# A change to a kernel

A Trainium2 kernel in raw Bass. Each change is traced through the code before it is run; then its result is given, and at the end why.

## The inputs

From the reference program:

~~~python
kernel_name = 'mk_flamingo_gated_d2_seqx_r8_1964a2'
~~~

The reference program's inputs, by name, type and shape:

~~~text
x: float32 [4, 256, 256]
ctx_2048: float32 [4, 256, 256]
g_xattn: float32 [2]
g_ffn: float32 [2]
L0_ffn_w_router: float32 [256, 16]
L0_ffn_we1: float32 [16, 256, 128]
L0_ffn_we3: float32 [16, 256, 128]
L0_ffn_we2: float32 [16, 128, 256]
L0_ffn_ws1: float32 [256, 512]
L0_ffn_ws3: float32 [256, 512]
L0_ffn_ws2: float32 [512, 256]
L1_xattn_wq: float32 [256, 256]
L1_xattn_bq: float32 [256]
L1_xattn_wkv: float32 [512, 256]
L1_xattn_bkv: float32 [512]
L1_xattn_wp: float32 [256, 256]
L1_xattn_bp: float32 [256]
L1_ffn_router_w: float32 [8, 256]
L1_ffn_gate_up_proj: float32 [8, 256, 1024]
L1_ffn_down_proj: float32 [8, 512, 256]
L1_ffn_shared_gate_w: float32 [256, 512]
L1_ffn_shared_up_w: float32 [256, 512]
L1_ffn_shared_down_w: float32 [512, 256]
~~~

## The kernel

This version passes the check below. Parts that the changes do not touch are left out, as marked.

~~~python
from contextlib import ExitStack
import numpy as np
import concourse.bass as bass
from concourse import mybir
ALU = mybir.AluOpType
ACT = mybir.ActivationFunctionType
AX = mybir.AxisListType
F32 = mybir.dt.float32
BF16 = mybir.dt.bfloat16
F16 = mybir.dt.float16
I32 = mybir.dt.int32
U32 = mybir.dt.uint32
# ... lines 13 to 26 left out
def program(nc, x, ctx_2048, g_xattn, g_ffn, w_router0, we1, we3, we2, ws1, ws3, ws2,
            wq, bq, wkv, bkv, wp, bp, router1, gate_up, down, sgate, sup, sdown, out):
    B, S, _ = x.shape
    T = B * S
    C = T // P
    CB = S // P
    HC = C // 2
    E0, _, H0 = we1.shape
    E1, _, F2 = gate_up.shape
    I1 = F2 // 2
    HALF = BANK
    NHALF = T // HALF
# ... lines 39 to 41 left out
    U0 = U0S + U0R
    UNITS = U0 + U1S
# ... lines 44 to 47 left out
    NT = T // P + E1 - 1
# ... lines 49 to 53 left out
    with ExitStack() as es:
# ... lines 55 to 58 left out
        ps = es.enter_context(nc.psum_tensor("ps", [P, 8, BANK], F32))
        xd = nc.dram_tensor("dispatched", [NT * P, D], F32)
        yd = nc.dram_tensor("expert_out", [NT * P, D], F32)
# ... lines 62 to 80 left out
        before = sb("before", [P, P], BF16)
# ... lines 82 to 85 left out
        rt1h = sb("rt1h", [P, KC, E1], F32R)
        rt1l = sb("rt1l", [P, KC, E1], F32R)
# ... lines 88 to 104 left out
        coef8 = sb("coef8", [P, B, CB, 2, 2])
        pr = sb("pr", [P, C, E0])
        lg = sb("lg", [P, C, E0])
# ... lines 108 to 112 left out
        tile_idx = sb("tile_idx", [P, NT])
# ... lines 114 to 116 left out
        ohb = sb("ohb", [P, C, E1], BF16)
        cnt = [sb(f"cnt{i}", [P, C, E1]) for i in range(4)]
        tl = [sb(f"tl{i}", [P, E1]) for i in range(4)]
        tcmp = sb("tcmp", [P, NT, E1])
        texp = sb("texp", [P, NT])
        texp_i = sb("texp_i", [P, NT], I32)
        slot = sb("slot", [P, C])
        slot_i = sb("slot_i", [P, C], U32)
        mx = sb("mx", [P, CB, NH])
        MS = sb("MS", [P, CB, 2, SPLIT, NH], F16)
        MT = sb("MT", [P, S], F16)
        rden = sb("rden", [P, CB, NH])
        qtmp = sb("qtmp", [P, CB, D])
# ... lines 130 to 134 left out
        WD = sb("WD", [P, E1, JI, D])
        with ExitStack() as early:
# ... lines 137 to 157 left out
            rt1 = sb("rt1", [E1, D], F32, early)
            bkv_r = sb("bkv_r", [1, 2 * D], F32, early)
            KS = [sb(f"KS{i}", [P, NH, SPLIT, DH], F16, early) for i in range(2)]
        WG = sb("WG", [P, E1, KC, F2])
# ... lines 162 to 175 left out
        with ExitStack() as early:
            QT = sb("QT", [P, HP, T], F16, early)
            PT = [sb(f"PT{i}", [P, 2, CB, S], F32, early) for i in range(2)]
# ... lines 179 to 211 left out
        s_lnst = sem("s_lnst")
# ... lines 213 to 239 left out
        s_hl = sem("s_hl")
# ... lines 241 to 261 left out
        s_oev = sem("s_oev")
# ... lines 263 to 266 left out
        s_oout = sem("s_oout")
# ... lines 268 to 270 left out
        s_x4l = sem("s_x4l")
        s_r1 = sem("s_r1")
        s_lg1 = sem("s_lg1")
        s_oh = sem("s_oh")
        s_cnt = sem("s_cnt")
        s_slot = sem("s_slot")
        s_xs = sem("s_xs")
        s_zero = sem("s_zero")
        s_scat = sem("s_scat")
        s_wg = sem("s_wg")
        s_wdl = sem("s_wdl")
        s_xt = [sem(f"s_xt{i}") for i in range(2)]
        s_xtr = sem("s_xtr")
        s_xtc = sem("s_xtc")
        s_gu = sem("s_gu")
        s_tsil = sem("s_tsil")
        s_th = sem("s_th")
        s_htr = sem("s_htr")
        s_htc = sem("s_htc")
        s_y = sem("s_y")
        s_yt = sem("s_yt")
        s_yst = [sem(f"s_yst{i}") for i in range(2)]
        s_yg = [sem(f"s_yg{i}") for i in range(C)]
# ... lines 294 to 299 stand in the diff
        def head_bank(c):
            return 6 + c % 2 if c < 3 else (7 if c < 6 else 6)
        def heads(ap, w):
            return ap[:, :, 0:NH * (DH + 1)].rearrange("p c (h d) -> p c h d", h=NH)[:, :, :, w]
        def tok(ap):
            return ap.rearrange("b (s p) d -> p (b s) d", p=P)
        ORDER = [(u, t) for u in range(U0 - 2) for t in range(NHALF)]
        ORDER += [(U0 - 2, 0), (U0 - 1, 0), (U0 - 2, 1), (U0 - 1, 1)]
        ORDER += [(U0, 0), (U0 + 1, 0), (U0, 1), (U0 + 1, 1)] + \
                 [(u, t) for u in range(U0 + 2, UNITS) for t in range(NHALF)]
        N0, NALL = NHALF * U0, NHALF * UNITS
        def split_buf(u):
            return u % 3 if u < U0 else (u - U0) % 3
        def buffer_free(u):
            if u < U0 + 3:
                return NHALF * (u - 2) if 3 <= u < U0 else 0
            return ORDER.index((u - 3, NHALF - 1)) + 1
        def unit_weights(u):
            if u < U0S:
                f = slice(u * P, (u + 1) * P)
                return (ws1[:, f], ws3[:, f], ws2[f, :])
            u -= U0S
            if u < U0R:
# ... lines 323 to 328 left out
        def _(sp):
# ... lines 330 to 355 left out
            sp.dma_start(xd.ap().rearrange("(t p) d -> p t d", p=P),
                         zero[:].unsqueeze(1).to_broadcast([P, NT, D])).then_inc(s_zero, 16)
            for u in range(2, U0):
# ... lines 359 to 369 left out
            for u in range(U0, U0 + 2):
                load_unit(u)
            for u in range(U0 + 2, UNITS):
# ... lines 373 to 375 left out
            sp.wait_ge(s_pv, B * HP)
            for e in range(E1):
# ... lines 378 to 384 left out
            sp.wait_ge(s_dn, ORDER.index((U0 + 2, 1)) + 1)
            load_tile(0)
            load_tile(1)
            for i in range(2, NT):
# ... lines 389 to 391 left out
            store_tile(NT - 2)
            store_tile(NT - 1)
# ... lines 394 to 398 left out
        def _(pool):
# ... lines 400 to 414 left out
            nc.gpsimd.iota(tile_idx[:], pattern=[[1, NT]], base=0, channel_multiplier=0,
                           allow_small_or_imprecise_dtypes=True).then_inc(s_const2, 1)
            for h in range(2):
                c = slice(h * HC, (h + 1) * HC)
# ... lines 419 to 428 left out
            def split_weights(u):
                pool.wait_ge(s_whi, u + 1)
                w = split_buf(u)
                nc.gpsimd.tensor_tensor(wlo[w][:], wraw[u % 2][:], whi[w][:].bitcast(F32),
                                        ALU.subtract).then_inc(s_wlo, 1)
            def low_hidden(n):
                i = n % 2
                pool.wait_ge(s_hh, n + 1)
                nc.gpsimd.tensor_tensor(hL[i][:], hF[i][:], hH[i][:].bitcast(F32), ALU.subtract).then_inc(s_hl, 1)
            split_weights(0)
            split_weights(1)
            for i, (lo, full, hi) in enumerate(((WKL, WKVT, WKH), (bkvl, bkv_r, bkvh), (CXL, CXT, CXH))):
                pool.wait_ge(s_kvh, i + 1)
                nc.gpsimd.tensor_tensor(lo[:], full[:], hi[:].bitcast(F32), ALU.subtract).then_inc(s_kvl, 1)
            pool.wait_ge(s_const2, 6)
            nc.gpsimd.affine_select(out=before[:], in_=ones_b[:], compare_op=ALU.is_gt, fill=0.0, base=0,
                                    pattern=[[1, P]], channel_multiplier=-1).then_inc(s_const2, 1)
            nnewt = [0]
            def newton(n, lo, hi):
                def chain(ins):
                    nnewt[0] += 1
                    ins.then_inc(s_newt, 1)
                    pool.wait_ge(s_newt, nnewt[0])
                v, t, r = ve[:, lo:hi], nt[:, lo:hi], rstd[:, lo:hi]
                pool.wait_ge(s_seed, n)
                for _ in range(3):
                    chain(nc.gpsimd.tensor_tensor(t, r, r, ALU.mult))
                    chain(nc.gpsimd.tensor_tensor(t, t, v, ALU.mult))
                    chain(nc.gpsimd.tensor_scalar(t, t, -0.5, 1.5, ALU.mult, ALU.add))
                    chain(nc.gpsimd.tensor_tensor(r, r, t, ALU.mult))
# ... lines 459 to 465 stand in the diff
                if n % NHALF and 1 <= u < 5:
                    select_heads(u - 1)
                if n == N0 - 2:
                    newton(1, 0, HC)
            def query_bias(c):
                pool.wait_ge(s_qscale, c + 1)
                nc.gpsimd.tensor_tensor(W3[:, c, :], W3[:, c, :], bq_b[:], ALU.add).then_inc(s_qbias, 1)
            def query_low(c):
                pool.wait_ge(s_qhi, c + 1)
                qv = W3[:, c, :].rearrange("p (h d) -> p h d", h=NH)
# ... lines 476 to 482 stand in the diff
            for c in range(C):
                query_low(c)
                if c + 2 < C:
                    query_bias(c + 2)
            pool.wait_ge(s_x3q, 2)
# ... lines 488 to 500 stand in the diff
            pool.wait_ge(s_zero, 16)
            for c in range(C):
                pool.wait_ge(s_xs, c + 1)
                nc.gpsimd.indirect_dma_start(out=xd.ap(), out_offset=bass.IndirectOffsetOnAxis(ap=slot_i[:, c:c + 1], axis=0),
                                             in_=XN[:, c, :], in_offset=None).then_inc(s_scat, 16)
            for i in range(2):
                pool.wait_ge(s_yst[i], 16 * ((NT + 1 - i) // 2))
            for c in range(C):
                nc.gpsimd.indirect_dma_start(out=XN[:, c, :], out_offset=None, in_=yd.ap(),
                                             in_offset=bass.IndirectOffsetOnAxis(ap=slot_i[:, c:c + 1], axis=0))\
                    .then_inc(s_yg[c], 16)
        @block.scalar
        def _(act):
            def copy_out(name, k, dst, src_of, dt=F32):
                j = JOB[name] + k
                act.wait_ge(s_tr, j + 1)
                bank = ps[:, 6 + j % 2, :]
                if dt is not F32:
                    bank = bank.bitcast(dt)
                nc.scalar.copy(dst, src_of(bank)).then_inc(s_trc, 1)
            def kc_view(n):
                return lambda b: b[:, 0:KC * n].rearrange("p (k n) -> p k n", k=KC)
            def norm_half(n, chunks):
                act.wait_ge(s_lnst, n)
# ... lines 525 to 539 left out
            norm_half(1, range(HC, C))
# ... lines 541 to 544 left out
            copy_out("router1", 0, rt1h[:], kc_view(E1))
            act.wait_ge(ld["rt0"], 16)
            nc.scalar.copy(rt0h[:], rt0[:]).then_inc(s_rth, 1)
            def split_weights(u):
                act.wait_ge(s_wld[u % 2], 48 * (u // 2 + 1))
                if buffer_free(u):
                    act.wait_ge(s_dn, buffer_free(u))
                nc.scalar.copy(whi[split_buf(u)][:], wraw[u % 2][:]).then_inc(s_whi, 1)
            split_weights(0)
            split_weights(1)
# ... lines 555 to 579 left out
            norm_half(2, range(HC, C))
# ... lines 581 to 584 left out
            def side0(u):
                if u == 0:
                    act.wait_ge(s_lsub, 1)
                    nc.scalar.activation(pr[:], lg[:], ACT.Exp).then_inc(s_lexp, 1)
# ... lines 589 to 608 left out
            for n in range(N0):
# ... lines 610 to 612 left out
                if n % NHALF == 0 and u + 2 < U0:
                    split_weights(u + 2)
# ... lines 615 to 628 left out
            norm_half(3, range(HC))
            copy_out("xn3_q", 0, QXT[:, :, 0:HALF], kc_view(HALF), BF16)
            norm_half(4, range(HC, C))
# ... lines 632 to 650 left out
            def tail(b, part):
                cols = slice(b * S, (b + 1) * S)
                if part == 0:
                    act.wait_ge(s_otr, b + 1)
                    nc.scalar.copy(QXT[:, :, cols], kc_view(S)(ps[:, 7, :].bitcast(BF16))).then_inc(s_ot, 1)
                if part == 1:
                    act.wait_ge(s_lnst, 5 + b)
                    for c in range(b * CB, (b + 1) * CB):
                        ins = nc.scalar.activation(XN[:, c, :], X[:, c, :], ACT.Identity, bias=nmr[:, c:c + 1],
                                                   scale=rstd[:, c:c + 1])
                    ins.then_inc(s_xn4, 1)
                if part == 2:
                    act.wait_ge(s_x4tr, b + 1)
                    nc.scalar.copy(XH[:, :, cols], kc_view(S)(ps[:, 6, :])).then_inc(s_x4h, 1)
            row_maxima(0)
            for b in range(B):
                for r in range(HP):
                    n = b * HP + r
                    if r == 5:
                        sums_out(b, 0)
                    act.wait_ge(s_st, n + 1)
                    if n >= 2:
                        act.wait_ge(s_pv, n - 1)
                    nc.scalar.activation(PT[n % 2][:].rearrange("p a m n -> p a (m n)"),
                                         ps[:, 2 + 2 * (n % 2):4 + 2 * (n % 2), :], ACT.Exp).then_inc(s_exp, 1)
                    if b == 0 and r in HEADS_AT:
# ... lines 677 to 693 stand in the diff
            split_weights(U0 + 2)
            hidden_silu(N0 + 1)
            tail(B - 1, 1)
            tail(B - 1, 2)
            hidden_high(N0 + 1)
            act.wait_ge(s_lsub, 2)
            nc.scalar.activation(score[:], red[:], ACT.Exp, scale=-1.0).then_inc(s_lexp, 1)
            for n in range(N0 + 2, NALL):
                hidden_silu(n)
                hidden_high(n)
                if n == N0 + 3:
                    split_weights(U0 + 3)
            def tile_in(i):
                act.wait_ge(s_xtr, i + 1)
                if i >= 2:
                    act.wait_ge(s_gu, i - 1)
                nc.scalar.copy(xtT[i % 2][:], ps[:, 7, 0:D]
                               .rearrange("p (k n) -> p k n", k=KC)).then_inc(s_xtc, 1)
            tile_in(0)
            for i in range(NT):
                if i + 1 < NT:
                    tile_in(i + 1)
                act.wait_ge(s_gu, i + 1)
# ... lines 717 to 724 left out
        def _(dve):
# ... lines 726 to 749 left out
            def norm_stats(lo, hi):
                for c in range(lo, hi):
                    ins = nc.vector.bn_stats(stats[:, c, :], X[:, c, :])
                step(ins)
                for c in range(lo, hi):
                    ins = nc.vector.bn_aggr(mv[:, c, :], stats[:, c, :])
                step(ins)
                v, t, r = ve[:, lo:hi], nt[:, lo:hi], rstd[:, lo:hi]
                step(nc.vector.tensor_scalar(v, mv[:, lo:hi, 1], 1e-5, None, ALU.add))
                step(nc.vector.tensor_scalar(t.bitcast(I32), v.bitcast(I32), 1, None, ALU.logical_shift_right))
                step(nc.vector.tensor_scalar(r.bitcast(I32), t.bitcast(I32), -1.0, RSQRT_SEED, ALU.mult, ALU.add))
                for _ in range(3):
                    step(nc.vector.scalar_tensor_tensor(t, r, -0.5, r, ALU.mult, ALU.mult))
                    step(nc.vector.tensor_tensor(t, t, v, ALU.mult))
                    step(nc.vector.scalar_tensor_tensor(r, t, 1.5, r, ALU.add, ALU.mult))
                return nc.vector.scalar_tensor_tensor(nmr[:, lo:hi], mv[:, lo:hi, 0], -1.0, r, ALU.mult, ALU.mult)
            def norm_seed(lo, hi):
                for c in range(lo, hi):
                    ins = nc.vector.bn_stats(stats[:, c, :], X[:, c, :])
                step(ins)
                for c in range(lo, hi):
                    ins = nc.vector.bn_aggr(mv[:, c, :], stats[:, c, :])
                step(ins)
                v, t, r = ve[:, lo:hi], nt[:, lo:hi], rstd[:, lo:hi]
                step(nc.vector.tensor_scalar(v, mv[:, lo:hi, 1], 1e-5, None, ALU.add))
                step(nc.vector.tensor_scalar(t.bitcast(I32), v.bitcast(I32), 1, None, ALU.logical_shift_right))
                nc.vector.tensor_scalar(r.bitcast(I32), t.bitcast(I32), -1.0, RSQRT_SEED, ALU.mult, ALU.add)\
                    .then_inc(s_seed, 1)
# ... lines 778 to 782 left out
            def layernorm(n):
                norm_stats(0, C).then_inc(s_lnst, 1)
                dve.wait_ge(s_lnst, n)
                norm_chunks(0, HC).then_inc(s_xnD, 1)
# ... lines 787 to 809 left out
            for h in range(2):
                dve.wait_ge(s_cv, h + 1)
                c = slice(h * HC, (h + 1) * HC)
# ... lines 813 to 815 left out
            nc.vector.tensor_tensor(rt1l[:], ps[:, 6 + j % 2, 0:KC * E1].rearrange("p (k n) -> p k n", k=KC),
                                    rt1h[:].bitcast(F32), ALU.subtract).then_inc(s_rt1l, 1)
# ... lines 818 to 824 left out
            for h in range(2):
                c = slice(h * HC, (h + 1) * HC)
# ... lines 827 to 833 left out
            for c2 in range(CB):
                sxv = sx[:].rearrange("p (b c k) -> p b c k", c=CB, k=KC)[:, :, c2, :]
                ins = nc.vector.tensor_tensor(coef8[:, :, c2], wdeq[:].rearrange("p (b n k) -> p b n k", n=2, k=KC),
                                              sxv.unsqueeze(2).to_broadcast([P, B, 2, KC]), ALU.mult)
# ... lines 838 to 844 left out
            for c in range(C):
                dve.wait_ge(s_a0mm, c + 1)
                for k in range(KC):
                    for n in range(2):
                        xo = X[:, c, n * P:(n + 1) * P]
                        ins = nc.vector.scalar_tensor_tensor(xo, ps[:, c % 4, k * D + n * P:k * D + (n + 1) * P],
                                                             coef8[:, c // CB, c % CB, n, k:k + 1], xo,
# ... lines 852 to 872 left out
            def top_four(k):
                if k == 0:
# ... lines 875 to 879 left out
                    step(nc.vector.tensor_copy(lg[:], pr[:]))
                pick_first(lg[:], E0, red[:])
                step(nc.vector.scalar_tensor_tensor(lg[:], oh[:], -2.0, lg[:], ALU.mult, ALU.add))
                if k == TOPK0 - 1:
                    step(nc.vector.tensor_scalar(oh[:], lg[:], 0.0, None, ALU.is_lt))
# ... lines 885 to 888 left out
                                                 ALU.mult, ALU.mult))
                    step(nc.vector.tensor_tensor(cw0[:], tw[:], bc(red2[:], E0), ALU.mult))
            def combine(n):
                u, t = ORDER[n]
                dve.wait_ge(s_dn, n + 1)
                for m in range(n):
                    if ORDER[m] == (u - 1, t):
                        dve.wait_ge(s_comb, m + 1)
                for i in range(CH):
                    c = t * CH + i
                    col = i * D
                    weight = tg[:, 3:4] if u >= U0 else cs0[:] if u < U0S else cw0[:, c, u - U0S:u - U0S + 1]
                    ins = nc.vector.scalar_tensor_tensor(
                        X[:, c, :], ps[:, 4 + col // BANK, col % BANK:col % BANK + D],
                        weight, X[:, c, :], ALU.mult, ALU.add)
                ins.then_inc(s_comb, 1)
            def hidden(n):
                i = n % 2
                dve.wait_ge(s_sil, n + 1)
                if n >= 2:
                    dve.wait_ge(s_hl, n - 1)
                nc.vector.tensor_tensor(hF[i][:], sil[i][:], ps[:, 2 * i + 1, :], ALU.mult).then_inc(s_h, 1)
            def low_hidden(n):
                i = n % 2
                dve.wait_ge(s_hh, n + 1)
                if n >= 2:
                    dve.wait_ge(s_dn, n - 1)
                nc.vector.tensor_tensor(hL[i][:], hF[i][:], hH[i][:].bitcast(F32), ALU.subtract).then_inc(s_hl, 1)
            def int8_spread():
                dve.wait_ge(s_swB, 1)
                dve.wait_ge(ld["bias"], 32)
                bank = spread_bank
                nc.vector.tensor_scalar(swq_b[:], ps[:, bank, 0:D], DH ** -0.5, None, ALU.mult)
                nc.vector.tensor_scalar(swp_b[:], ps[:, bank, D:2 * D], tg[:, 1:2], None, ALU.mult)
                nc.vector.tensor_scalar(bq_b[:], bq_b[:], DH ** -0.5, None, ALU.mult)
                nc.vector.tensor_scalar(bp_b[:], bp_b[:], tg[:, 1:2], None, ALU.mult).then_inc(s_swr, 1)
            def side0(u):
                if u < TOPK0:
                    top_four(u)
                if u + 2 < C:
                    keys_low(u + 2)
                if u in (C, C + 1):
                    int8_weights(u - C)
                if u == C + 3:
                    int8_spread()
            keys_low(0)
            keys_low(1)
            step(nc.vector.tensor_scalar(cs0[:], tg[:, 2:3], 1.0 / (TOPK0 + 1.0), None, ALU.mult))
# ... lines 937 to 942 stand in the diff
                    step(nc.vector.tensor_reduce(red[:], lps, AX.X, ALU.max))
                    nc.vector.tensor_tensor(lg[:], lps, bc(red[:], E0), ALU.subtract).then_inc(s_lsub, 1)
                else:
                    combine(n - 1)
                    if n % NHALF:
                        side0(u)
                if n == N0 - 2:
                    dve.wait_ge(s_comb, n)
                    norm_seed(0, HC)
            def quant_half(h):
                c = slice(h * HC, (h + 1) * HC)
                dve.wait_ge(s_xnA, 3 + h)
                int8_scales(sx[:, c], rx[:, c], XN[:, c])
                quant_int8(QC[:, c], XN[:, c], W3[:, c], rx[:, c]).then_inc(s_x3q, 1)
            combine(N0 - 1)
            def query_scale(c):
                dve.wait_ge(s_qmm, c + 1)
                nc.vector.scalar_tensor_tensor(W3[:, c, :], ps[:, 4 + c % 2, 0:D], sx[:, c:c + 1], swq_b[:],
# ... lines 961 to 967 stand in the diff
            SR = CB * NH // 4
            def score_max(b, r):
                n = b * SR + r
                c2, q = r // (NH // 4), r % (NH // 4)
                bank = 2 * (r % 2) if b == 0 else 0
                dve.wait_ge(s_smm, n + 1)
                nc.vector.tensor_reduce(mx[:, c2, 4 * q:4 * q + 4].rearrange("p (i two) -> p two i", two=2),
                                        ps[:, bank:bank + 2, :].rearrange("p a (i m) -> p a i m", i=2),
                                        AX.X, ALU.max).then_inc(s_smax, 1)
            def max_operand(b):
                dve.wait_ge(s_smax, (b + 1) * SR)
                for c2 in range(CB):
                    for a in range(2):
                        ins = nc.vector.tensor_scalar(MS[:, c2, a, 0, :], mx[:, c2, :], -1.0, None, ALU.mult)
                step(ins)
                for c2 in range(CB):
                    for a in range(2):
                        ins = nc.vector.scalar_tensor_tensor(MS[:, c2, a, 1, :], mx[:, c2, :], -1.0,
                                                             MS[:, c2, a, 0, :], ALU.mult, ALU.subtract)
                ins.then_inc(s_ms, 1)
            def attention_out(b, g):
                dve.wait_ge(s_ovt, 2 * b + g + 1)
                o = ps[:, 6 + g, :].rearrange("p (c h d) -> p c h d", c=CB, d=32)
                hs = slice(g * HP, (g + 1) * HP)
                step(nc.vector.reciprocal(rden[:, :, hs].unsqueeze(3), o[:, :, :, DH:DH + 1]))
                for c2 in range(CB):
                    xo = XN[:, b * CB + c2, :].rearrange("p (h d) -> p h d", h=NH)[:, hs]
                    ins = nc.vector.tensor_tensor(xo, o[:, c2, :, 0:DH], bc(rden[:, c2, hs], DH), ALU.mult)
                ins.then_inc(s_oev, 1)
                dve.wait_ge(s_oev, 2 * b + g + 1)
            def tail(b, part):
                c = slice(b * CB, (b + 1) * CB)
                if part == 0:
                    int8_scales(so[:, c], ro[:, c], XN[:, c])
                if part == 1:
                    quant_int8(QC[:, c], XN[:, c], qtmp[:], ro[:, c]).then_inc(s_oq, 1)
                if part == 2:
                    dve.wait_ge(s_omm, b + 1)
                    dve.wait_ge(s_xbias, 1)
                    for c2 in range(CB):
                        cc = b * CB + c2
                        step(nc.vector.scalar_tensor_tensor(otmp[:], ps[:, 7, c2 * D:(c2 + 1) * D], so[:, cc:cc + 1],
                                                            swp_b[:], ALU.mult, ALU.mult))
                        ins = nc.vector.tensor_tensor(X[:, cc, :], X[:, cc, :], otmp[:], ALU.add)
                        if c2 == CB - 1:
                            ins.then_inc(s_oout, 1)
                        else:
                            step(ins)
                if part == 3:
                    dve.wait_ge(s_oout, b + 1)
                    norm_seed(b * CB, (b + 1) * CB)
                if part == 4:
                    dve.wait_ge(s_x4h, b + 1)
                    cols = slice(b * S, (b + 1) * S)
                    nc.vector.tensor_tensor(XL[:, :, cols], ps[:, 6, :].rearrange("p (k n) -> p k n", k=KC),
# ... lines 1023 to 1029 stand in the diff
            for c in range(HC, C):
                query_scale(c)
            for r in range(SR // 2, SR):
                score_max(0, r)
            max_operand(0)
            for b in range(B):
                for r in range(HP):
# ... lines 1037 to 1042 stand in the diff
                        tail(b - 1, 0)
                    if b and r == 2:
                        tail(b - 1, 1)
                    if b and r == 4:
                        tail(b - 1, 2)
                    if b and r == 5:
                        tail(b - 1, 3)
                    if r == 6:
# ... lines 1051 to 1065 stand in the diff
            tail(B - 1, 5)
            dve.wait_ge(s_lg1, B)
            pick_first(lg[:, :, 0:E1], E1, red[:])
            nc.vector.tensor_copy(ohb[:], oh[:, :, 0:E1]).then_inc(s_oh, 1)
            dve.wait_ge(s_oh, 1)
            nc.vector.tensor_copy(nt[:], red[:]).then_inc(s_lsub, 1)
            dve.wait_ge(s_lexp, 2)
            step(nc.vector.tensor_scalar(red2[:], score[:], 1.0, None, ALU.add))
            step(nc.vector.reciprocal(score[:], red2[:]))
            for c in range(C):
                nc.vector.tensor_scalar(XN[:, c, :], XN[:, c, :], score[:, c:c + 1], None, ALU.mult).then_inc(s_xs, 1)
            combine(N0 + 1)
            hidden(N0 + 2)
            dve.wait_ge(s_cnt, 1)
            CE = C * E1
            total = ps[:, 7, CE:2 * CE].rearrange("p (c e) -> p c e", e=E1)
            step(nc.vector.tensor_copy(cnt[0][:], total))
            step(nc.vector.tensor_copy(cnt[1][:], cnt[0][:]))
            a, d = 1, 2
            sft = 1
            while sft < C:
                nc.vector.tensor_copy(cnt[d][:, 0:sft], cnt[a][:, 0:sft])
                step(nc.vector.tensor_tensor(cnt[d][:, sft:], cnt[a][:, sft:], cnt[a][:, 0:C - sft], ALU.add))
# ... lines 1089 to 1095 left out
            while sft < E1:
                nc.vector.tensor_copy(tl[d][:, 0:sft], tl[a][:, 0:sft])
                step(nc.vector.tensor_tensor(tl[d][:, sft:], tl[a][:, sft:], tl[a][:, 0:E1 - sft], ALU.add))
                a, d, sft = d, a, 2 * sft
            tend = tl[a]
            step(nc.vector.tensor_tensor(tcmp[:], bc(tile_idx[:], E1), tend[:].unsqueeze(1).to_broadcast([P, NT, E1]),
                                         ALU.is_ge))
            step(nc.vector.tensor_reduce(texp[:], tcmp[:], AX.X, ALU.add))
            step(nc.vector.tensor_scalar(texp_i[:], texp[:], float(E1 - 1), None, ALU.min))
# ... lines 1105 to 1107 left out
            step(nc.vector.tensor_tensor(cnt[3][:], cnt[3][:], tl[3][:].unsqueeze(1).to_broadcast([P, C, E1]), ALU.add))
            step(nc.vector.tensor_tensor(cnt[3][:], cnt[3][:], ps[:, 7, 0:CE].rearrange("p (c e) -> p c e", e=E1),
                                         ALU.add))
            step(nc.vector.tensor_tensor(cnt[3][:], cnt[3][:], oh[:, :, 0:E1], ALU.mult))
            step(nc.vector.tensor_reduce(slot[:], cnt[3][:], AX.X, ALU.add))
            nc.vector.tensor_copy(slot_i[:], slot[:]).then_inc(s_slot, 1)
            for n in range(N0 + 3, NALL):
                hidden(n)
                combine(n - 1)
                low_hidden(n)
                if n == N0 + 3:
                    u = U0 + 3
# ... lines 1120 to 1136 left out
            for i in range(NT):
# ... lines 1138 to 1145 left out
        def _(pe):
# ... lines 1147 to 1204 left out
            for c in range(C):
                if c >= 4:
                    pe.wait_ge(s_a0ev, c - 3)
                for k in range(KC):
                    ins = nc.tensor.matmul(ps[:, c % 4, k * D:(k + 1) * D], QXT[:, k, c * P:(c + 1) * P],
                                           QCT[:, k, (c // CB) * S:(c // CB + 1) * S], start=True, stop=True)
# ... lines 1211 to 1215 left out
            def router(o, chunks, rh, rl, E):
                for n, c in enumerate(chunks):
                    for k in range(KC):
                        ins = three(o[:, n * E:(n + 1) * E], XH[:, k, c * P:(c + 1) * P], XL[:, k, c * P:(c + 1) * P],
                                    rh[:, k, :], rl[:, k, :], k == 0, k == KC - 1)
                return ins
# ... lines 1222 to 1242 left out
            def down_unit(n):
                (u, t), i = ORDER[n], n % 2
                w = split_buf(u)
                pe.wait_ge(s_hl, n + 1)
# ... lines 1247 to 1278 left out
            for n in range(N0):
                up(n)
                if n == 0:
                    pe.wait_ge(s_rtl, 1)
                    router(ps[:, 6, :], range(C), rt0h, rt0l, E0).then_inc(s_rt, 1)
# ... lines 1284 to 1287 left out
            down_unit(N0 - 1)
            def rows(h):
                return slice(64 * (h % 2), 64 * (h % 2) + 64)
            SR = CB * NH // 4
            def queries(k):
# ... lines 1293 to 1296 left out
                for c in range(k * HC, (k + 1) * HC):
# ... lines 1298 to 1303 left out
            def queries_turn(c):
# ... lines 1305 to 1307 left out
                if c == 6:
                    pe.wait_ge(s_oev, 1)
                transposes(ps[:, head_bank(c), :], head_pieces(QS[c % 2]), ident_h, F16).then_inc(s_qtr, 1)
            def scores(b, r):
# ... lines 1312 to 1322 left out
                if q == 0:
                    pe.wait_ge(s_qtc, b * CB + c2 + 1)
                for h in range(4 * q, 4 * q + 4):
                    ins = nc.tensor.matmul(ps[:, bank + h % 2, (h % 4 // 2) * S:(h % 4 // 2 + 1) * S],
                                           QT[rows(h), h // 2, (b * CB + c2) * P:(b * CB + c2 + 1) * P],
                                           KT[rows(h), h // 2, b * S:(b + 1) * S], start=True, stop=True)
                ins.then_inc(s_smm, 1)
            def max_rows(b):
                pe.wait_ge(s_ms, b + 1)
                transposes(ps[:, 0, :], [MS[:, c2].rearrange("p a g h -> p (a g h)") for c2 in range(CB)],
                           ident_h, F16).then_inc(s_mtr, 1)
            def scores_t(b, r):
                n = b * HP + r
                if r == 0:
                    pe.wait_ge(s_mt, b + 1)
                if n >= 2:
                    pe.wait_ge(s_exp, n - 1)
                for m in range(CB):
                    for h in (2 * r, 2 * r + 1):
                        o = ps[:, 2 + 2 * (n % 2) + h % 2, m * S:(m + 1) * S]
                        nc.tensor.matmul(o, KT[rows(h), h // 2, (b * CB + m) * P:(b * CB + m + 1) * P],
                                         QT[rows(h), h // 2, b * S:(b + 1) * S], start=True, stop=False)
                        ins = nc.tensor.matmul(o, selh[rows(h), h, :], MT[rows(h), :], start=False, stop=True)
                ins.then_inc(s_st, 1)
            def values(b, r):
                n = b * HP + r
                pe.wait_ge(s_exp, n + 1)
                if r == 0 and b:
# ... lines 1351 to 1357 stand in the diff
                    else:
                        pe.wait_ge(s_qtc, 6)
                for h in (2 * r, 2 * r + 1):
                    j = 32 * (h % 4)
                    o = ps[j:j + 32, 6 + h // HP, (h // 4 % 2) * S:(h // 4 % 2 + 1) * S]
                    for m in range(CB):
                        ins = nc.tensor.matmul(o, V[:, b * CB + m, h * (DH + 1):h * (DH + 1) + 32],
                                               PT[n % 2][:, h % 2, m, :], start=(m == 0), stop=(m == CB - 1))
                ins.then_inc(s_pv, 1)
            def turn_out(b, g):
                pe.wait_ge(s_ovc, 2 * b + g + 1)
                transposes(ps[:, 6 + g, :], [OT[:, i * S + c2 * P:i * S + (c2 + 1) * P]
                                             for c2 in range(CB) for i in range(2)], ident).then_inc(s_ovt, 1)
# ... lines 1371 to 1376 stand in the diff
                    for c2 in range(CB):
                        c = b * CB + c2
                        for k in range(KC):
                            ins = nc.tensor.matmul(ps[:, 7, c2 * D:(c2 + 1) * D], QXT[:, k, c * P:(c + 1) * P],
                                                   WPT[:, k, :], start=(k == 0), stop=(k == KC - 1))
                    ins.then_inc(s_omm, 1)
# ... lines 1383 to 1394 stand in the diff
            queries_turn(0)
            queries_turn(1)
            for r in range(SR // 2):
                scores(0, r)
            pe.wait_ge(s_qtc, 2)
            queries(1)
            queries_turn(2)
            for r in range(SR // 2, SR):
                scores(0, r)
            max_rows(0)
            for b in range(B):
                for r in range(HP):
                    scores_t(b, r)
                    if b + 1 < B:
                        scores(b + 1, r)
                    if b and r == 1:
                        turn_out(b - 1, 1)
                    if r == 5:
                        turn_out(b, 0)
# ... lines 1414 to 1434 stand in the diff
            tail(B - 1, 2)
            tail(B - 1, 3)
            down_unit(N0 + 1)
            up(N0 + 2)
            pe.wait_ge(s_oh, 1)
            CE = C * E1
            m = ohb[:].rearrange("p c e -> p (c e)")
            nc.tensor.matmul(ps[:, 7, 0:CE], before[:], m, start=True, stop=True)
            nc.tensor.matmul(ps[:, 7, CE:2 * CE], ones_b[:], m, start=True, stop=True).then_inc(s_cnt, 1)
            for n in range(N0 + 3, NALL):
                up(n)
                down_unit(n - 1)
            def tile_in(i):
                pe.wait_ge(s_xt[i % 2], 16 * (i // 2 + 1))
                if i:
                    pe.wait_ge(s_xtc, i)
                bank = ps[:, 7, 0:D]
                transposes(bank, [xt[i % 2][:, k * P:(k + 1) * P] for k in range(KC)], ident).then_inc(s_xtr, 1)
            def tile_up(i, e, half):
                if half == 0:
                    pe.wait_ge(s_xtc, i + 1)
                    if i >= 2:
# ... lines 1457 to 1463 left out
                pe.wait_ge(s_th, i + 1)
                if i:
                    pe.wait_ge(s_htc, i)
                transposes(ps[:, 5, :], [ht[i % 2][:, j * P:(j + 1) * P] for j in range(JI)], ident)\
                    .then_inc(s_htr, 1)
            def tile_down(i, e):
                pe.wait_ge(s_htc, i + 1)
                if i:
                    pe.wait_ge(s_yt, i)
                for j in range(JI):
                    ins = nc.tensor.matmul(ps[:, 6, 0:D], htT[i % 2][:, j, :],
                                           WD[:, e, j, :], start=(j == 0), stop=(j == JI - 1))
                ins.then_inc(s_y, 1)
            pe.wait_ge(s_slot, 1)
            pe.wait_ge(s_wg, 16 * E1)
            pe.wait_ge(s_wdl, 16 * E1)
            expert = {}
            tile_in(0)
            tile_in(1)
            expert[0] = pe.value_load(texp_i[0:1, 0:1], min_val=0, max_val=E1 - 1)
            pe.wait_ge(s_h, NALL - 1)
            tile_up(0, expert[0], 0)
# ... lines 1486 to 1498 stand in the diff
INPUTS = ["x", "ctx_2048", "g_xattn", "g_ffn", "L0_ffn_w_router", "L0_ffn_we1", "L0_ffn_we3", "L0_ffn_we2",
          "L0_ffn_ws1", "L0_ffn_ws3", "L0_ffn_ws2", "L1_xattn_wq", "L1_xattn_bq", "L1_xattn_wkv", "L1_xattn_bkv",
          "L1_xattn_wp", "L1_xattn_bp", "L1_ffn_router_w", "L1_ffn_gate_up_proj", "L1_ffn_down_proj",
          "L1_ffn_shared_gate_w", "L1_ffn_shared_up_w", "L1_ffn_shared_down_w"]
def kernel(**inputs):
    import concourse.bacc as bacc
    from concourse.bass_utils import run_bass_kernel_spmd as run
    nc = bacc.Bacc("TRN2", target_bir_lowering=False, num_devices=1)
    arrays, args = {}, []
    for name in INPUTS:
        a = np.ascontiguousarray(inputs[name])
        arrays[f"in_{name}"] = a
        args.append(nc.dram_tensor(f"in_{name}", a.shape, mybir.dt.from_np(a.dtype), kind="ExternalInput").ap())
    shape = inputs["x"].shape
    args.append(nc.dram_tensor("out_x", shape, F32, kind="ExternalOutput").ap())
    program(nc, *args)
    r = run(nc, [arrays], core_ids=[0])
    return r.results[0]["out_x"]
~~~

## The check

Each version is built for the chip and then run in the instruction-level simulator with its race detector on. The run must end, and the outputs must be finite and agree with the reference within bounds. A version can fail by a data race, a semaphore race, a deadlock, NaN or inf, wrong values, a read of memory that it has not written, or a refusal by the build. The simulator fills memory that was never written with NaN and refuses most reads of bytes that still belong to an earlier tile.

## Change 1, to the kernel above

~~~diff
--- before.py
+++ after.py
@@ -294,6 +294,8 @@
         s_last = sem("s_last")
         s_out = sem("s_out")
         HEADS_AT = {0: 3, 1: 4, 2: 5, 6: 6, 7: 7}
+        def router_bank(b):
+            return 7 if b < B - 2 else 6
         spread_bank = 6 + JOB["wq"] % 2
         def kv_bank(c):
             return 4 + c if c < 2 else 6
@@ -459,7 +461,8 @@
                 chain(nc.gpsimd.tensor_tensor(t, mv[:, lo:hi, 0], r, ALU.mult))
                 nc.gpsimd.tensor_scalar(nmr[:, lo:hi], t, -1.0, None, ALU.mult).then_inc(s_lnst, 1)
             for n in range(N0):
-                low_hidden(n)
+                if n < N0 - 1:
+                    low_hidden(n)
                 u = n // NHALF
                 if n % NHALF == 0 and u + 2 < U0:
                     split_weights(u + 2)
@@ -476,7 +479,6 @@
                 for g in (2, 3):
                     ins = nc.gpsimd.tensor_tensor(QS[c % 2][:, :, g, :], qv, QS[c % 2][:, :, 0, :], ALU.subtract)
                 ins.then_inc(s_qst, 1)
-            newton(2, HC, C)
             pool.wait_ge(s_swr, 1)
             query_bias(0)
             query_bias(1)
@@ -488,13 +490,12 @@
             for c in range(C):
                 ins = nc.gpsimd.tensor_tensor(X[:, c, :], X[:, c, :], bp_b[:], ALU.add)
             ins.then_inc(s_xbias, 1)
-            for b in range(B):
-                newton(3 + b, b * CB, (b + 1) * CB)
+            for b in range(B - 1):
+                newton(2 + b, b * CB, (b + 1) * CB)
                 if b < 2:
                     split_weights(U0 + b)
-                if b == B - 2:
-                    low_hidden(N0)
-                    split_weights(U0 + 2)
+            low_hidden(N0)
+            split_weights(U0 + 2)
             for n in range(N0 + 1, N0 + 3):
                 low_hidden(n)
             pool.wait_ge(s_slot, 1)
@@ -677,17 +678,18 @@
                         queries_out(HEADS_AT[r])
                         if HEADS_AT[r] + 2 < C:
                             queries_high(HEADS_AT[r] + 2)
-                    if b and r == 2:
+                    if b >= 2 and r == 0:
+                        tail(b - 2, 2)
+                    if b and r == 3:
                         tail(b - 1, 0)
-                    if b and r == 6:
+                    if b and r == 7:
                         tail(b - 1, 1)
                     if b == B - 2 and r in (4, 5):
                         split_weights(U0 + r - 4)
                 if b + 1 < B:
                     row_maxima(b + 1)
-                if b:
-                    tail(b - 1, 2)
                 sums_out(b, 1)
+            tail(B - 2, 2)
             hidden_silu(N0)
             tail(B - 1, 0)
             hidden_high(N0)
@@ -937,6 +939,8 @@
             for n in range(N0):
                 u = n // NHALF
                 hidden(n)
+                if n == N0 - 1:
+                    low_hidden(n)
                 if n == 0:
                     dve.wait_ge(s_rt, 1)
                     lps = ps[:, 6, 0:C * E0].rearrange("p (c e) -> p c e", e=E0)
@@ -961,7 +965,7 @@
                                                ALU.mult, ALU.mult).then_inc(s_qscale, 1)
             quant_half(0)
             dve.wait_ge(s_comb, N0)
-            norm_seed(HC, C)
+            norm_stats(HC, C).then_inc(s_lnst, 1)
             for c in range(HC):
                 query_scale(c)
             quant_half(1)
@@ -1023,7 +1027,7 @@
                                             XH[:, :, cols].bitcast(F32), ALU.subtract).then_inc(s_x4l, 1)
                 if part == 5:
                     dve.wait_ge(s_r1, b + 1)
-                    nc.vector.tensor_copy(lg[:, c, 0:E1], ps[:, 6, 0:CB * E1].rearrange("p (c e) -> p c e", e=E1))\
+                    nc.vector.tensor_copy(lg[:, c, 0:E1], ps[:, router_bank(b), 0:CB * E1].rearrange("p (c e) -> p c e", e=E1))\
                         .then_inc(s_lg1, 1)
             for r in range(SR // 2):
                 score_max(0, r)
@@ -1037,6 +1041,8 @@
                     if b + 1 < B:
                         score_max(b + 1, r)
                     if b >= 2 and r == 0:
+                        tail(b - 2, 4)
+                    if b >= 2 and r == 2:
                         tail(b - 2, 5)
                     if b and r == 1:
                         attention_out(b - 1, 1)
@@ -1051,15 +1057,15 @@
                         attention_out(b, 0)
                 if b + 1 < B:
                     max_operand(b + 1)
-                if b:
-                    tail(b - 1, 4)
             attention_out(B - 1, 1)
             tail(B - 1, 0)
             tail(B - 1, 1)
-            tail(B - 2, 5)
+            tail(B - 2, 4)
             hidden(N0)
             tail(B - 1, 2)
-            tail(B - 1, 3)
+            dve.wait_ge(s_oout, B)
+            norm_stats((B - 1) * CB, B * CB).then_inc(s_lnst, 1)
+            tail(B - 2, 5)
             hidden(N0 + 1)
             combine(N0)
             tail(B - 1, 4)
@@ -1351,7 +1357,7 @@
                     pe.wait_ge(s_oev, 2 * b - 1)
                     pe.wait_ge(s_qtc, C)
                     if b >= 2:
-                        pe.wait_ge(s_lg1, b - 1)
+                        pe.wait_ge(s_x4l, b - 1)
                 if r == HP // 2:
                     if b:
                         pe.wait_ge(s_oout, b)
@@ -1371,6 +1377,8 @@
             def tail(b, part):
                 if part == 0:
                     pe.wait_ge(s_oq, b + 1)
+                    if b and b < B - 1:
+                        pe.wait_ge(s_lg1, b)
                     transposes(ps[:, 7, :], chunk_pieces(QC, b, CB), ident_b, BF16).then_inc(s_otr, 1)
                 if part == 1:
                     pe.wait_ge(s_ot, b + 1)
@@ -1383,12 +1391,14 @@
                 if part == 2:
                     pe.wait_ge(s_xn4, b + 1)
                     pe.wait_ge(s_oev, 2 * min(b + 1, B - 1) + 1)
-                    if b:
+                    if b == B - 1:
                         pe.wait_ge(s_lg1, b)
                     transposes(ps[:, 6, :], chunk_pieces(XN, b, CB), ident).then_inc(s_x4tr, 1)
                 if part == 3:
                     pe.wait_ge(s_x4l, b + 1)
-                    router(ps[:, 6, :], range(b * CB, (b + 1) * CB), rt1h, rt1l, E1).then_inc(s_r1, 1)
+                    if b < B - 2:
+                        pe.wait_ge(s_oev, 2 * (b + 2))
+                    router(ps[:, router_bank(b), :], range(b * CB, (b + 1) * CB), rt1h, rt1l, E1).then_inc(s_r1, 1)
             pe.wait_ge(s_const2, 11)
             pe.wait_ge(s_comb, N0)
             queries(0)
@@ -1414,21 +1424,22 @@
                     if b == 0 and r in HEADS_AT:
                         queries_turn(HEADS_AT[r])
                     if b >= 2 and r == 0:
+                        tail(b - 2, 2)
+                    if b >= 2 and r == 2:
                         tail(b - 2, 3)
+                    if b and r in (3, 4):
+                        tail(b - 1, r - 3)
                     if r:
                         values(b, r - 1)
-                    if b and r in (2, 3):
-                        tail(b - 1, r - 2)
-                    if b and r == 7:
-                        tail(b - 1, 2)
                 if b + 1 < B:
                     max_rows(b + 1)
                 values(b, HP - 1)
             turn_out(B - 1, 1)
-            tail(B - 2, 3)
+            tail(B - 2, 2)
             up(N0)
             tail(B - 1, 0)
             tail(B - 1, 1)
+            tail(B - 2, 3)
             pe.wait_ge(s_exp, B * HP)
             up(N0 + 1)
             down_unit(N0)
@@ -1486,13 +1497,15 @@
             tile_up(0, expert[0], 1)
             down_unit(NALL - 1)
             pe.wait_ge(s_comb, NALL)
+            expert[1] = pe.value_load(texp_i[0:1, 1:2], min_val=0, max_val=E1 - 1)
             for i in range(NT):
                 if i + 1 < NT:
-                    expert[i + 1] = pe.value_load(texp_i[0:1, i + 1:i + 2], min_val=0, max_val=E1 - 1)
                     tile_up(i + 1, expert[i + 1], 0)
                 tile_turn(i)
                 if i + 1 < NT:
                     tile_up(i + 1, expert[i + 1], 1)
+                if i + 2 < NT:
+                    expert[i + 2] = pe.value_load(texp_i[0:1, i + 2:i + 3], min_val=0, max_val=E1 - 1)
                 tile_down(i, expert[i])
                 if i + 2 < NT:
                     tile_in(i + 2)
~~~

### Trace

1. The hunks in order:
 - `router_bank(b)`: new, 7 for b < B-2, else 6.
 - Pool unit loop: `low_hidden` runs only for n < N0-1 (hL, `s_hl`).
 - Pool: `newton(2, HC, C)` removed (`s_seed`, `s_lnst`, nmr, rstd).
 - Pool: newtons renumbered to `2 + b` for b < B-1, then `low_hidden(N0)` and `split_weights(U0 + 2)`.
 - ACT: tail parts 0, 1 and 2 move to later turns (banks 6 and 7).
 - DVE unit loop: `low_hidden(N0-1)` added right after `hidden(N0-1)`.
 - DVE: `norm_seed(HC, C)` becomes `norm_stats(...).then_inc(s_lnst, 1)`.
 - DVE: part 5 reads `router_bank(b)`; parts 4 and 5 are rescheduled; the last batch's norm is done fully on DVE.
 - PE: `values` waits `s_x4l`; part 0 gains an `s_lg1` wait; part 2 keeps that wait only for the last batch; part 3 gains an `s_oev` wait and the new bank; the turns are reordered.
 - PE: expert `value_load`s move (texp_i).

2. Sizes. The views `ps[:, 7, c2*D:(c2+1)*D]` and `kc_view(S)` over one bank fit S = 256, D = 256, CB = 2, KC = 2. `HEADS_AT` ends at 7, so C = 8, B = 4, NHALF = 2. Turns up to r == 7 give HP = 8. N0 = 2*U0 stays symbolic.

3. `router_bank` on bank 7, trip b = 2. PE at r = 2 runs `tail(0, 3)`, waiting `s_oev` >= 4. Does DVE supply it? `attention_out(0, *)` and `attention_out(1, 0)` give 3, and `attention_out(1, 1)` at (2, 1) gives 4. Its own `turn_out(1, 1)` is issued at PE (2, 1), so nothing circles. DVE reads the logits at (2, 2). The next writer of bank 7 is PE `tail(1, 0)` at r = 3, which waits `s_lg1` >= 1. For b = 3, `tail(2, 0)` waits `s_lg1` >= 2, given at DVE (3, 2). Both close.

4. Bank 6, b = 2. `tail(0, 2)` at r = 0 waits `s_oev` >= 3, so `attention_out(1, 0)` has finished reading. ACT copies XH at its r = 0, after the Exp whose `scores_t` PE issued earlier. DVE part 4 at r = 0 raises `s_x4l` to 1. `values(2, 0)`, issued at PE r = 1, waits `s_x4l` >= b-1 = 1. Closed without the old `s_lg1` wait, since the logits are now in bank 7.

5. End of attention. PE issues `tail(2, 2)`, `up(N0)`, `tail(3, 0)`, `tail(3, 1)`, `tail(2, 3)`. ACT runs `tail(2, 2)`, `hidden_silu(N0)`, `tail(3, 0)`. DVE runs parts 0 and 1 of batch 3, then `tail(2, 4)`, `hidden(N0)`, `tail(3, 2)`, the norm, and `tail(2, 5)`. Each consumer's producer is issued earlier on its queue. Batch 2's logits go to bank 6 after `s_x4l` >= 3, and `tail(3, 2)` reuses that bank only after `s_lg1` >= 3. No cycle appears.

6. `s_seed` and `s_lnst`. The seeds are (0, HC) as 1 and part 3 of batches 0, 1, 2 as 2, 3, 4, and the newtons wait 1, 2, 3, 4. For `s_lnst`, Pool gives 3 and DVE now gives 4. Can DVE's increment overtake Pool's? `quant_half(0)` waits `s_xnA` >= 3, which comes from ACT `norm_half(3, ...)` after `act.wait_ge(s_lnst, n)` with n = 3, and it stands before the new `norm_stats`. Ordered. Pool then gives 5, 6, 7 and DVE gives 8. Before the 8, DVE passes `tail(2, 4)`, which needs `s_x4h` >= 3, hence `s_x4tr` 3, `s_xn4` 3 and `s_lnst` 7. Ordered as well.

7. `s_hl` now changes hands at N0-1. Pool's last early increment is `low_hidden(N0-2)`, bringing the count to N0-1. DVE's `low_hidden(N0-1)` should bring it to N0. PE's `down_unit(n)` has `pe.wait_ge(s_hl, n + 1)`: N0-1 for n = N0-2, and N0 for n = N0-1. Is DVE's increment ordered after Pool's?

8. The DVE waits before that increment:
 - `hidden(N0-1)`: `s_sil` >= N0 and `dve.wait_ge(s_hl, n - 1)`, which is N0-2. That covers Pool only through `low_hidden(N0-3)`.
 - `low_hidden(N0-1)`: `s_hh` >= N0 and `s_dn` >= N0-2. The latter is `down_unit(N0-3)`, which itself needed only `s_hl` >= N0-2.
 - `combine(N0-2)`, whose `s_dn` >= N0-1 would imply `s_hl` >= N0-1, is placed after the new line, in the `else` branch.
 - At the previous trip, `combine(N0-3)` waits `s_dn` >= N0-2, and `norm_seed(0, HC)` waits only for DVE's own work.
None reaches `s_hl` = N0-1.

9. Does ACT or PE carry the order indirectly? `s_hh` >= N0 says the hH of N0-2 and N0-1 is written. Pool `low_hidden(N0-2)` is a reader of `s_hh` >= N0-1, so it is a consumer beside that chain. hH alternates by n % 2, so writing hH[1] for N0-1 reuses nothing from N0-2. On PE, `up(n)` opens the trip and the final `down_unit(N0 - 1)` stands after the loop, which fits `down_unit(N0-2)` coming after `up(N0-1)`. The sources of `s_sil` >= N0 therefore need not wait for `s_hl` = N0-1. The bodies of `hidden_silu`, `hidden_high` and `up`, and the loop's `down_unit` line, are left out. No printed line supplies the edge.

10. Consequence with values: `s_hl` = N0-2, Pool is still on `low_hidden(N0-2)`, and ACT has finished both hH halves. DVE subtracts into hL[1] and increments to N0-1. PE's wait for `down_unit(N0-2)` then passes, although hL[0] is not yet written by Pool. The Trainium skill's architecture page says that engines run in parallel and synchronise only through semaphores, so Pool's earlier place in the program gives nothing. The other handover, `low_hidden(N0+3)` on DVE, follows `combine(N0+2)`, whose `s_dn` >= N0+3 means `s_hl` had already reached N0+3. That edge is what is missing here.

11. Handing back to Pool: `low_hidden(N0)` needs `s_hh` >= N0+1, which follows DVE's `hidden(N0)`, long after DVE passed `combine(N0-1)` with `s_dn` >= N0. Ordered. hL[1] itself is free by `s_dn` >= N0-2, and hL, hF and hH are SBUF operands legal for DVE.

12. Pool cycle check: `newton(2)`, `split_weights(U0)` (ACT at (2, 4)), `newton(3)` (seed at (2, 5)), `split_weights(U0+1)` (ACT at (2, 5)), `newton(4)` (seed at (3, 5)), then `low_hidden(N0)`. ACT `tail(1, 1)` at (2, 7) needs only `newton(3)`. Closed.

13. Expert loads: `expert[1]` is loaded before the loop and `expert[i+2]` at trip i, each before its `tile_up`, all after `s_slot`. The last load is for NT-1. Closed.

14. Weighing: banks, norm counts and queue order close. The open fault is `s_hl`, where Pool's and DVE's increments can each meet PE's wait for N0-1. Reading stale hL would be its follow-on, but the ambiguous wait is met first. Forecast: a semaphore race, unless a left-out line orders the two increments.

Verdict before the run: it fails with a semaphore race (chance of passing: 17 in 100).

### Result

The version failed with a semaphore race.

~~~text
SemaphoreRace: DVE (I-2240) increments semaphore 160:s_hl from 39 to 40 and is not ordered after PE (I-4362)'s wait for it >= 39, which can be met by Pool (I-456) (incremented it to 39) and also by this update: on hardware the wait may pass after either.
~~~

## Trying a fix

Steps 7 to 10 found this fault. The message's 39 and 40 are N0 - 1 and N0: Pool's `low_hidden(N0 - 2)` gives 39, DVE's new `low_hidden(N0 - 1)` gives 40, and PE's wait is that of `down_unit(N0 - 2)`. DVE needs a wait for 39.

~~~diff
--- before.py
+++ after.py
@@ -941,4 +941,5 @@
                 hidden(n)
                 if n == N0 - 1:
+                    dve.wait_ge(s_hl, n)
                     low_hidden(n)
                 if n == 0:
~~~

The wait for `s_hl` >= N0 - 1 puts DVE's increment after all the Pool increments that PE's wait counts. Pool's `low_hidden(N0 - 2)` needs only `s_hh` >= N0 - 1, which likely follows from `hidden(N0 - 2)`, already issued by DVE, so no circle forms. Later handovers of `s_hl` pass through `s_dn`. The remaining risk is a second fault in the moved tails or the `s_lnst` handovers, where the trace and a recount found none. Chance of passing: 85 in 100.

The patched version passed the check.

The pass confirms that the added wait orders the two increments; the patched version was not run on a chip. The patch cures the fault. It gives up the overlap of DVE's `low_hidden(N0 - 1)` with Pool's `low_hidden(N0 - 2)` and keeps the rest of the change. Placing `low_hidden(N0 - 1)` after `combine(N0 - 2)` would give the same order through `s_dn` >= N0 - 1 (step 8); that was not run. The forecast's "likely follows from `hidden(N0 - 2)`" rests on left-out ACT lines.

## Why change 1 failed

The message reports a breach of this rule: an increment that a wait for at least a count did not count, but that could also meet the wait in place of a counted one, must be ordered after that wait, or after the increments that the wait counted. Before the change Pool made these increments one after another on its own queue, so the last of them always came after those that PE's wait counted.

On hardware the results could be wrong (not run there). The skill's overview says engines run in parallel and synchronise only through semaphores. If DVE came first, PE could read `hL[0]` before Pool wrote the values for that trip.

The trace in hindsight. The forecast before the run was right, and by the real cause. Steps 7 and 8 decided it and hold. Step 9 rested partly on left-out bodies (`hidden_silu`, `hidden_high`, `up`); the message settles that they supply no order. Step 10's stale `hL[0]` is a consequence, not shown by a run. The pass of the patched version agrees with the closings in steps 3 to 6 and 11 to 13, as far as the simulator checks. No second fault showed.

To carry over. When one iteration of a counted semaphore's producer moves to another engine, check that the new engine's increment is ordered, directly or through other semaphores, after each wait that does not count it, or after the increments which that wait counts. Look at what stands before that increment, not after it.
